# A change to a kernel

A Trainium2 kernel in raw Bass. Each change is traced through the code before it is run; then its result is given, and at the end why.

## The inputs

From the reference program:

~~~python
kernel_name = 'mk_flamingo_gated_d1_seqx_r8_87c24e'
~~~

The reference program's inputs, by name, type and shape:

~~~text
x: float32 [4, 512, 128]
ctx_2048: float32 [4, 77, 256]
mask_BxS2_if0: int32 [4, 77]
g_xattn: float32 [1]
g_ffn: float32 [1]
L0_xattn_W_in: float32 [128, 128]
L0_xattn_b_in: float32 [128]
L0_xattn_g_res: float32 [128]
L0_xattn_g_init: float32 [256]
L0_ffn_norm_gamma: float32 [128]
L0_ffn_slot_norm_gamma: float32 [128]
L0_ffn_slot_embeds: float32 [8, 64, 128]
L0_ffn_w1: float32 [8, 128, 512]
L0_ffn_b1: float32 [8, 512]
L0_ffn_w2: float32 [8, 512, 128]
L0_ffn_b2: float32 [8, 128]
~~~

## The kernel

This version passes the check below. Parts that the changes do not touch are left out, as marked.

~~~python
from contextlib import ExitStack
import numpy as np
import concourse.bass as bass
from concourse import mybir
F32 = mybir.dt.float32
BF16 = mybir.dt.bfloat16
F32R = mybir.dt.float32r
I32 = mybir.dt.int32
ALU = mybir.AluOpType
ACT = mybir.ActivationFunctionType
AX = mybir.AxisListType
P = 128
B, N, D = 4, 512, 128
NT = N // P
PL, DG = 77, 256
E, S = 8, 64
ES = E * S
ET = ES // P
HID = 4 * D
HT = HID // P
BS = B * S
LN_EPS = 1e-5
RMS_EPS = 1e-5
DEPOOL_EPS = 0.001
NORM_FLOOR = 1e-12
VROWS = E * HT + E + 3
V_B2, V_GRES, V_NG, V_SG = E * HT, E * HT + E, E * HT + E + 1, E * HT + E + 2
C_ID = 0
C_DEC = C_ID + P
C_TRI = C_DEC + PL + 1
C_Q = C_TRI + PL
C_BLK = C_Q + 1
C_SEL = C_BLK + B * B
C_ROWS = C_SEL + B
C_GINIT = C_ROWS + D
C_GATES = C_GINIT + D
C_ALL = C_GATES + 2
# ... lines 38 to 52 left out
def flamingo_kernel(nc, x, ctx_in, lens, W_in, b_in, slot_embeds, w1, w2, small, out):
    with ExitStack() as stack:
        def sb(name, shape, dt=F32):
            return stack.enter_context(nc.sbuf_tensor(name, shape, dt))
        def ps(name, shape=(P, 512)):
            return stack.enter_context(nc.psum_tensor(name, list(shape), F32))
        def sem(name):
            return stack.enter_context(nc.semaphore(name))
# ... lines 61 to 63 left out
        x1 = sb("x1", [P, B, N])
# ... lines 65 to 70 left out
        WT = sb("WT", [P, D])
# ... lines 72 to 98 left out
        var1 = sb("var1", [P, B * NT])
        c1 = sb("c1", [P, B * NT])
        stats2 = sb("stats2", [P, NT, 6])
        mv2 = sb("mv2", [P, NT, 2])
        floor2 = sb("floor2", [P, NT])
        var2 = sb("var2", [P, NT])
        c2 = sb("c2", [P, NT])
        ms = sb("ms", [P, B + ET])
        rms = sb("rms", [P, B + ET])
        z1 = sb("z1", [P, NT, D])
        hT = sb("hT", [P, NT, P])
        z = sb("z", [P, NT, D])
        zs = sb("zs", [P, NT, D + 1])
        zT_hi = sb("zT_hi", [P, NT, P], F32R)
        zT_lo = sb("zT_lo", [P, NT, P], F32R)
        cmax = sb("cmax", [P, ES])
        nmD = sb("nmD", [P, ET])
        nm_rows = sb("nm_rows", [P, ES])
        nmC = sb("nmC", [P, NT])
# ... lines 118 to 121 left out
        Dn = sb("Dn", [P, NT, ES])
        C = sb("C", [P, NT, ES])
        CT = sb("CT", [P, B, ET, N])
# ... lines 125 to 131 left out
        pL = [ps(f"pL{i}") for i in range(4)]
# ... lines 133 to 169 left out
        s_dve = sem("s_dve")
        s_var1 = sem("s_var1")
        s_c1 = sem("s_c1")
        s_centred = sem("s_centred")
        z1_ready = sem("z1_ready")
        t_done = sem("t_done")
        t_out = sem("t_out")
        bc_done = sem("bc_done")
        onehot_ready = sem("onehot_ready")
        a2_done = sem("a2_done")
        x1_ready = sem("x1_ready")
        var2_ready = sem("var2_ready")
        c2_ready = sem("c2_ready")
        z_ready = sem("z_ready")
        zlo_ready = sem("zlo_ready")
        snlo_ready = sem("snlo_ready")
        zs_ready = sem("zs_ready")
        logits_done = sem("logits_done")
        max_done = sem("max_done")
        expD_done = sem("expD_done")
        expC_done = sem("expC_done")
        cmax_begun = sem("cmax_begun")
# ... lines 192 to 194 left out
        nm_rows_ready = sem("nm_rows_ready")
        shifted = sem("shifted")
        slotsT_done = sem("slotsT_done")
        slotsT_ready = sem("slotsT_ready")
        s_ones = sem("s_ones")
# ... lines 200 to 210 left out
        sc_ready = sem("sc_ready")
        block = stack.enter_context(nc.Block())
        PER_BATCH = NT + 2
        def t_use(b, k):
            return 2 + PER_BATCH * b + k
        K_HT, K_ZT = 0, NT + 1
        def k_C(i, last):
            return i + (0 if last else 1)
        T2 = t_use(B - 1, NT)
        @block.sync
        def _(sp):
            sp.dma_start(x_sb[:, 0, :], x[0].rearrange("(p t) d -> p (t d)", t=NT)).then_inc(ld_x[0], 16)
            sp.dma_start(cst[:], small).then_inc(ld["small"], 16)
            sp.dma_start(W_sb[:], W_in).then_inc(ld["W"], 16)
            sp.dma_start(slot_raw[:], slot_embeds.rearrange("e s d -> (e s) d").rearrange("(j p) d -> p j d", p=P)).then_inc(ld["slots"], 16)
            for b in range(1, B):
                sp.dma_start(x_sb[:, b, :], x[b].rearrange("(p t) d -> p (t d)", t=NT)).then_inc(ld_x[b], 16)
            for e in range(E):
                sp.dma_start(w1_sb[:, e, :], w1[e]).then_inc(ld_w[e], 16)
                sp.dma_start(w2_sb[:, e, :, :], w2[e].rearrange("(j p) d -> p j d", p=P)).then_inc(ld_w[e], 16)
            for b in range(B):
                sp.wait_ge(y_ready, b + 1)
                sp.dma_start(out[b].rearrange("(p t) d -> p (t d)", t=NT), y_sb[:, b, :]).then_inc(st_y, 16)
            sp.wait_ge(st_y, 16 * B)
        @block.gpsimd
        def _(pool):
            nc.gpsimd.memset(half_neg[:], -0.5).then_inc(s_half, 1)
            nc.gpsimd.iota(iota[:], [[1, N]], base=0, channel_multiplier=0,
                           allow_small_or_imprecise_dtypes=True).then_inc(s_iota, 1)
            nc.gpsimd.memset(ms[:], 1.0).then_inc(s_ms, 1)
            nc.gpsimd.memset(ones_bf[:, 0:PL], 1.0).then_inc(s_bf, 1)
            nc.gpsimd.memset(ones_bf[:, PL:], 0.0).then_inc(s_bf, 1)
            pool.wait_ge(ld["lens"], 16)
            nc.gpsimd.tensor_copy(lens_f[:], lens_i[:]).then_inc(s_lensf, 1)
            pool.wait_ge(ld["small"], 16)
            nc.gpsimd.tensor_copy(blk_bf[:], cst[0:PL, C_BLK:C_BLK + B * B].rearrange("p (b c) -> p b c", b=B)).then_inc(s_bf, 1)
            nc.gpsimd.memset(zs[:, :, D:], 1.0).then_inc(s_ones, 1)
            def pow_half(dst, src, parts, n):
                return nc.gpsimd.tensor_tensor(dst, src, half_neg[0:parts, 0:n], ALU.pow)
            pool.wait_ge(s_half, 1)
            pool.wait_ge(s_var1, 1)
            pow_half(c1[:, 0:NT], var1[:, 0:NT], P, NT).then_inc(s_c1, 1)
            pool.wait_ge(s_ms0, 1)
            pow_half(rms[0:PL, 0:1], ms[0:PL, 0:1], PL, 1).then_inc(s_rms, 1)
            nc.gpsimd.memset(cap[:], float(PL - 1)).then_inc(s_cap, 1)
            pool.wait_ge(s_msr, 1)
            pow_half(rms[:, 1:], ms[:, 1:], P, B + ET - 1).then_inc(s_rms, 1)
            def second_scale(c):
                pool.wait_ge(var2_ready, c + 1)
                pow_half(c2[:], var2[:], P, NT).then_inc(c2_ready, 1)
            second_scale(0)
            pool.wait_ge(s_var1, 2)
            pow_half(c1[:, NT:], var1[:, NT:], P, NT * (B - 1)).then_inc(s_c1, 1)
            def norm1(c):
                tiles = bass.ds(c * NT, NT)
                mean = mv1[:, tiles, 0:1].broadcast_to([P, NT, D])
                nc.gpsimd.tensor_tensor(z1[:], x_sb[:, c, :].rearrange("p (t d) -> p t d", d=D), mean, ALU.subtract).then_inc(s_centred, 1)
                pool.wait_ge(s_centred, c)
                nc.gpsimd.tensor_tensor(z1[:], z1[:], c1[:, tiles].rearrange("p (t a) -> p t a", a=1).broadcast_to([P, NT, D]), ALU.mult).then_inc(z1_ready, 1)
            def keep_z(b):
                pool.wait_ge(logits_done, 4 * b + 1)
                pool.wait_ge(z_ready, b + 1)
                nc.gpsimd.tensor_tensor(zs[:, :, 0:D], z[:], zs[:, :, D:].broadcast_to([P, NT, D]), ALU.mult).then_inc(zs_ready, 1)
            pool.wait_ge(s_c1, 2)
            with pool.Fori(0, B - 1) as b:
                norm1(b + 1)
                keep_z(b)
                second_scale(b + 1)
            keep_z(B - 1)
        @block.scalar
        def _(act):
            act.dma_start(lens_i[:], lens).then_inc(ld["lens"], 16)
            act.dma_start(ctx_sb[:], ctx_in.rearrange("b p d -> p b d")).then_inc(ld["ctx"], 16)
            act.dma_start(patch[PL:PL + 1, :, :], b_in.rearrange("(a c d) -> a c d", a=1, c=1).broadcast_to([1, B, D])).then_inc(ld["bin"], 16)
            act.wait_ge(ld["ctx"], 16)
            for b in range(B):
                if b:
                    act.wait_ge(s_ctxss, b)
                nc.scalar.activation(ctx_sq[:], ctx_sb[:, b, :], ACT.Square, accum_out=ctx_ss[:, b:b + 1]).then_inc(s_ctxss, 1)
            act.wait_ge(ld["slots"], 16)
            for j in range(ET):
                if j:
                    act.wait_ge(s_slotss, j)
                nc.scalar.activation(slot_sq[:], slot_raw[:, j, :], ACT.Square, accum_out=slot_ss[:, j:j + 1]).then_inc(s_slotss, 1)
            act.wait_ge(ld["small"], 16)
            nc.scalar.activation(tanh_g[:], cst[:, C_GATES:C_GATES + 2], ACT.Tanh).then_inc(s_tanh, 1)
            def copy_out(u, dst, bank):
                act.wait_ge(t_done, u + 1)
                nc.scalar.activation(dst, pT[bank][:].rearrange("p (t q) -> p t q", q=P), ACT.Copy).then_inc(t_out, 1)
            def out_hT(c, u, bank):
                act.wait_ge(a2_done, c)
                copy_out(u, hT[:], bank)
            def out_zT(u, bank):
                copy_out(u, zT_hi[:], bank)
            def exp_C(b, i):
                act.wait_ge(max_done, 4 * b + i + 1)
                nc.scalar.activation(C[:, i, :], pL[i][:], ACT.Exp, bias=nmC[:, i:i + 1], accum_out=sumC[:, i:i + 1]).then_inc(expC_done, 1)
            def exp_D(b, i):
                act.wait_ge(shifted, 4 * b + i + 1)
                nc.scalar.activation(Dn[:, i, :], Dn[:, i, :], ACT.Exp).then_inc(expD_done, 1)
            def out_C(b, i, last):
                k = k_C(i, last)
                copy_out(t_use(b, k), CT[:, b, :, i * P:(i + 1) * P], k % 2)
            def out_rows(b):
                act.wait_ge(nmT_done, b + 1)
                nc.scalar.activation(nm_rows[:], pR[:], ACT.Copy).then_inc(nm_rows_ready, 1)
            def out_slotsT(b):
                act.wait_ge(slotsT_done, b + 1)
                nc.scalar.activation(slotsT[:, :, b, :], pM[:].rearrange("p (e s) -> p e s", e=E), ACT.Copy,
                                     scale=cols[:, V_NG:V_NG + 1]).then_inc(slotsT_ready, 1)
            def batch(b, last):
                act.wait_ge(max_done, 4 * b + 1)
                nc.scalar.activation(cmax[:], pL[0][:], ACT.Copy).then_inc(cmax_begun, 1)
                exp_C(b, 0)
                exp_C(b, 1)
                if not last:
                    out_hT(b + 1, t_use(b, K_HT), 0)
                exp_C(b, 2)
                out_C(b, 0, last)
                exp_C(b, 3)
                out_C(b, 1, last)
                out_C(b, 2, last)
                out_rows(b)
                out_C(b, 3, last)
                exp_D(b, 0)
                exp_D(b, 1)
                exp_D(b, 2)
                exp_D(b, 3)
                if not last:
                    out_zT(t_use(b, K_ZT), K_ZT % 2)
                out_slotsT(b)
            copy_out(0, hT[:], 0)
            act.wait_ge(s_depp, 1)
            nc.scalar.activation(depool[:, 0, :], pL[3][0:PL + 1, 0:D], ACT.Copy).then_inc(s_dep0, 1)
            act.wait_ge(s_count, 1)
            for b in range(B):
                nc.scalar.activation(plug_blk[:, b, :], count[:], ACT.Relu, scale=cst[0:B, C_SEL + b:C_SEL + b + 1]).then_inc(s_plug, 1)
            act.wait_ge(s_depp, 2)
            nc.scalar.activation(depool[:, 1:, :], pL[3][0:PL + 1, D:].rearrange("p (b d) -> p b d", d=D), ACT.Copy).then_inc(s_dep, 1)
            act.wait_ge(s_gg, 1)
            act.wait_ge(s_snTp, 1)
            nc.scalar.activation(snT[:], pL[2][:], ACT.Copy, scale=gn_gs[:, 0:1]).then_inc(s_snT, 1)
            act.wait_ge(s_snT, 1)
            nc.scalar.activation(snT_hi[:], snT[:], ACT.Copy).then_inc(s_snT, 1)
            out_zT(1, 1)
            act.wait_ge(s_cols, 1)
            with act.Fori(0, B - 1) as b:
                batch(b, False)
            batch(B - 1, True)
            for e in range(E):
                if e >= 2:
                    act.wait_ge(eoT_done, e - 1)
                for j in range(HT):
                    k = e * HT + j
                    act.wait_ge(h_done, k // 2 + 1)
                    nc.scalar.activation(h[:, e % 2, j, :], pL[(k // 2) % 4][:, (k % 2) * BS:(k % 2 + 1) * BS],
                                         ACT.Gelu, bias=cols[:, k:k + 1]).then_inc(gelu_done, 1)
        @block.vector
        def _(dve):
            steps = [0]
            def step(ins):
                steps[0] += 1
                ins.then_inc(s_dve, 1)
                dve.wait_ge(s_dve, steps[0])
            def mean_var1(b):
                dve.wait_ge(ld_x[b], 16)
                for t in range(NT):
                    last = nc.vector.bn_stats(stats1[:, b * NT + t, :], x_sb[:, b, t * D:(t + 1) * D])
                step(last)
                for t in range(NT):
                    last = nc.vector.bn_aggr(mv1[:, b * NT + t, :], stats1[:, b * NT + t, :])
                step(last)
            def shift_var1(b0, b1_):
                return nc.vector.tensor_scalar(var1[:, b0 * NT:b1_ * NT], mv1[:, b0 * NT:b1_ * NT, 1], 1e-10 / (1 + 1e-5), None, ALU.add)
            def make_onehot(c):
                dve.wait_ge(bc_done, c + 1)
                nc.vector.tensor_scalar(onehot[:], pR[0:PL + 1, :], cst[0:PL + 1, C_Q:C_Q + 1], None, ALU.is_equal).then_inc(onehot_ready, 1)
            def residual1(c):
                dve.wait_ge(a2_done, c + 1)
                nc.vector.scalar_tensor_tensor(x1[:, c, :], pM[:], tanh_g[:, 0:1], x_sb[:, c, :], ALU.mult, ALU.add).then_inc(x1_ready, 1)
            def stats_of_x1(c):
                for t in range(NT):
                    last = nc.vector.bn_stats(stats2[:, t, :], x1[:, c, t * D:(t + 1) * D])
                return last
            def aggregate():
                for t in range(NT):
                    last = nc.vector.bn_aggr(mv2[:, t, :], stats2[:, t, :])
                return last
            def clamp_var2(link):
                k = NORM_FLOOR ** 2 / D
                link(nc.vector.tensor_scalar(floor2[:], mv2[:, :, 1], LN_EPS, k, ALU.add, ALU.mult))
                nc.vector.tensor_tensor(var2[:], mv2[:, :, 1], floor2[:], ALU.max).then_inc(var2_ready, 1)
            def zT_rest(u, bank):
                dve.wait_ge(t_out, u + 1)
                nc.vector.tensor_tensor(zT_lo[:].rearrange("d t q -> d (t q)"), pT[bank][:],
                                        zT_hi[:].bitcast(F32).rearrange("d t q -> d (t q)"), ALU.subtract).then_inc(zlo_ready, 1)
            def norm2(c):
                dve.wait_ge(c2_ready, c + 1)
                if not isinstance(c, int):
                    dve.wait_ge(zs_ready, c)
                for t in range(NT):
                    last = nc.vector.tensor_scalar(z[:, t, :], x1[:, c, t * D:(t + 1) * D], mv2[:, t, 0:1], c2[:, t:t + 1],
                                                   ALU.subtract, ALU.mult)
                last.then_inc(z_ready, 1)
            def norm1(c):
                for t in range(NT):
                    last = nc.vector.tensor_scalar(z1[:, t, :], x_sb[:, c, t * D:(t + 1) * D], mv1[:, c * NT + t, 0:1],
                                                   c1[:, bass.ds(c * NT + t, 1)], ALU.subtract, ALU.mult)
                last.then_inc(z1_ready, 1)
            def scale_patches(b0, b1_):
                for b in range(b0, b1_):
                    last = nc.vector.scalar_tensor_tensor(patch[0:PL, b, :], ctx_sb[:, b, 0:D], rms[0:PL, b:b + 1],
                                                          cst[0:PL, C_GINIT:C_GINIT + D], ALU.mult, ALU.mult)
                last.then_inc(s_patch, 1)
            mean_var1(0)
            shift_var1(0, 1).then_inc(s_var1, 1)
            dve.wait_ge(s_cum, 1)
            step(nc.vector.tensor_scalar(bound_w[:], pR[0:PL, 0:B], 1.0, float(N), ALU.is_lt, ALU.mult))
# ... lines 429 to 458 left out
            last.then_inc(s_slotn, 1)
            nc.vector.tensor_tensor(gn_gs[:], cols[:, V_NG:V_NG + 1], cols[:, V_SG:V_SG + 1], ALU.mult).then_inc(s_gg, 1)
            dve.wait_ge(s_tanh, 1)
            residual1(0)
            dve.wait_ge(x1_ready, 1)
            step(stats_of_x1(0))
            step(aggregate())
# ... lines 466 to 468 left out
            mean_var1(3)
            shift_var1(1, B).then_inc(s_var1, 1)
            dve.wait_ge(s_snT, 2)
            nc.vector.tensor_tensor(snT_lo[:], snT[:], snT_hi[:].bitcast(F32), ALU.subtract).then_inc(snlo_ready, 1)
            zT_rest(1, 1)
            base = steps[0]
            LINKS = 4
            LAST_LINKS = 1
            def batch(b, last_b):
                links = [0]
                def link(ins):
                    links[0] += 1
                    ins.then_inc(s_dve, 1)
                    dve.wait_ge(s_dve, base + LINKS * b + links[0])
                def token_max(i):
                    dve.wait_ge(logits_done, 4 * b + i + 1)
                    return nc.vector.tensor_reduce(nmC[:, i:i + 1], pL[i][:], AX.X, ALU.max, negate=True)
                def slot_max(i):
                    if i == 1:
                        dve.wait_ge(cmax_begun, b + 1)
                    else:
                        dve.wait_ge(max_done, 4 * b + i)
                    return nc.vector.tensor_tensor(cmax[:], cmax[:], pL[i][:], ALU.max)
                token_max(0).then_inc(max_done, 1)
                token_max(1)
                slot_max(1).then_inc(max_done, 1)
                if not last_b:
                    make_onehot(b + 1)
                token_max(2)
                slot_max(2).then_inc(max_done, 1)
                token_max(3)
                slot_max(3).then_inc(max_done, 1)
                if not last_b:
                    residual1(b + 1)
                dve.wait_ge(cmaxT_done, b + 1)
                if not last_b:
                    dve.wait_ge(x1_ready, b + 2)
                nc.vector.tensor_reduce(nmD[:], pR[:].rearrange("p (j n) -> p j n", n=P), AX.X, ALU.max, negate=True).then_inc(nm_ready, 1)
                if not last_b:
                    link(stats_of_x1(b + 1))
                dve.wait_ge(expC_done, 4 * b + NT)
                nc.vector.reciprocal(rC[:, b, :], sumC[:]).then_inc(rC_ready, 1)
                if not last_b:
                    link(aggregate())
                    clamp_var2(link)
                for i in range(NT):
                    dve.wait_ge(nm_rows_ready, b + 1)
                    nc.vector.tensor_tensor(Dn[:, i, :], pL[i][:], nm_rows[:], ALU.add).then_inc(shifted, 1)
                if not last_b:
                    norm2(b + 1)
                    zT_rest(t_use(b, K_ZT), K_ZT % 2)
                dve.wait_ge(slots_done, b + 1)
                nc.vector.reciprocal(rD[:, 0:ET - 1], pM[:, 0:(ET - 1) * (D + 1)].rearrange("p (j d) -> p j d", d=D + 1)[:, :, D])
                link(nc.vector.reciprocal(rD[:, ET - 1:], pR[:, D:D + 1]))
                nc.vector.tensor_tensor(slots_sb[:, 0:ET - 1, :], pM[:, 0:(ET - 1) * (D + 1)].rearrange("p (j d) -> p j d", d=D + 1)[:, :, 0:D],
                                        rD[:, 0:ET - 1].rearrange("p (j a) -> p j a", a=1).broadcast_to([P, ET - 1, D]), ALU.mult)
                nc.vector.tensor_scalar(slots_sb[:, ET - 1, :], pR[:, 0:D], rD[:, ET - 1:], None, ALU.mult).then_inc(slots_out, 1)
                assert links[0] == (LAST_LINKS if last_b else LINKS), links
            with dve.Fori(0, B - 1) as b:
                batch(b, False)
            batch(B - 1, True)
            dve.wait_ge(rC_ready, B)
            nc.vector.tensor_scalar(scC[:], rC[:], tanh_g[:, 1:2], None, ALU.mult).then_inc(sc_ready, 1)
            dve.wait_ge(sc_ready, 1)
            def out_eo(i):
                dve.wait_ge(eo_done, i + 1)
                nc.vector.tensor_copy(eo[:, i, :, :], pT[i % 2][:].rearrange("p (b d) -> p b d", b=B)).then_inc(eo_ready, 1)
            for e in range(E):
# ... lines 537 to 540 left out
                nc.vector.tensor_scalar(eoT[:, :, e * S:(e + 1) * S], bank[:, 0:BS].rearrange("p (b s) -> p b s", b=B),
                                        cols[:, V_B2 + e:V_B2 + e + 1], None, ALU.add).then_inc(eoT_ready, 1)
            out_eo(ET - 1)
            for b in range(B):
# ... lines 545 to 550 left out
        def _(pe):
            mm = nc.tensor.matmul
            pe.wait_ge(ld["small"], 16)
            pe.wait_ge(s_lensf, 1)
            mm(pR[0:PL, 0:B], cst[0:PL, C_TRI:C_TRI + PL], lens_f[:], start=True, stop=True).then_inc(s_cum, 1)
            nc.tensor.transpose(pL[0][:, 0:VROWS], cst[0:VROWS, C_ROWS:C_ROWS + D], cst[0:VROWS, C_ID:C_ID + VROWS]).then_inc(s_colsp, 1)
            pe.wait_ge(ld["W"], 16)
            nc.tensor.transpose(pL[1][:, 0:D], W_sb[:], ident).then_inc(s_WTp, 1)
            def transposes(u, bank, srcs, free):
                if free:
                    pe.wait_ge(t_out, u - 1)
                for k, src in enumerate(srcs):
                    last = nc.tensor.transpose(pT[bank][:, k * P:(k + 1) * P], src, ident)
                last.then_inc(t_done, 1)
            def tr_hT(c, u, bank, free=True):
                pe.wait_ge(z1_ready, c + 1)
                transposes(u, bank, [z1[:, t, :] for t in range(NT)], free)
            def tr_zT(c, u, bank, free=True):
                pe.wait_ge(z_ready, c + 1)
                transposes(u, bank, [z[:, t, :] for t in range(NT)], free)
            def spread_plug(c):
                mm(pR[0:PL + 1, :], ones_bf[:], plug_blk[:, c, :].rearrange("b (p t) -> b t p", t=NT), start=True, stop=True).then_inc(bc_done, 1)
            def residual_sum(c, u):
                pe.wait_ge(t_out, u + 1)
                pe.wait_ge(onehot_ready, c + 1)
                for t in range(NT):
                    mm(pM[:, t * D:(t + 1) * D], hT[:, t, :], WT[:], start=True, stop=False)
                    last = mm(pM[:, t * D:(t + 1) * D], onehot[:, t * P:(t + 1) * P], depool[:, c, :], start=False, stop=True)
                last.then_inc(a2_done, 1)
            def logits(b, i):
                for n, (a, c) in enumerate(((zT_hi, snT_hi), (zT_lo, snT_hi), (zT_hi, snT_lo))):
                    last = mm(pL[i][:], a[:, i, :], c[:], start=(n == 0), stop=(n == 2))
                last.then_inc(logits_done, 1)
            pe.wait_ge(s_bf, 3)
            for b in range(B):
                pe.wait_ge(s_hits, b + 1)
                last = mm(pR[0:B, :], blk_bf[:, b, :], hits[:, b, :], start=(b == 0), stop=(b == B - 1))
            last.then_inc(s_cnt, 1)
            tr_hT(0, 0, 0, False)
            pe.wait_ge(ld["bin"], 16)
            pe.wait_ge(s_patch, 1)
            mm(pL[3][0:PL + 1, 0:D], cst[0:PL + 1, C_DEC:C_DEC + PL + 1], patch[:, 0, :], start=True, stop=True).then_inc(s_depp, 1)
            pe.wait_ge(s_plug, 1)
            spread_plug(0)
# ... lines 595 to 597 left out
            pe.wait_ge(s_patch, 2)
            mm(pL[3][0:PL + 1, D:], cst[0:PL + 1, C_DEC:C_DEC + PL + 1], patch[:, 1:, :].rearrange("p b d -> p (b d)"), start=True, stop=True).then_inc(s_depp, 1)
            pe.wait_ge(s_slotn, 1)
            for j in range(ET):
                last = nc.tensor.transpose(pL[2][:, j * P:(j + 1) * P], slot_n[:, j, :], ident)
            last.then_inc(s_snTp, 1)
            tr_zT(0, 1, 1, False)
            pe.wait_ge(snlo_ready, 1)
            pe.wait_ge(s_dep, 1)
            pe.wait_ge(s_plug, B)
            pe.wait_ge(zlo_ready, 1)
            for i in range(NT):
                logits(0, i)
            pe.wait_ge(s_ones, 1)
            def batch(b, last_b):
                def tr_C(i):
                    k = k_C(i, last_b)
                    pe.wait_ge(expC_done, 4 * b + i + 1)
                    transposes(t_use(b, k), k % 2, [C[:, i, j * P:(j + 1) * P] for j in range(ET)], True)
                def tr_cmax():
                    pe.wait_ge(max_done, 4 * b + NT)
                    for j in range(ET):
                        last = nc.tensor.transpose(pR[:, j * P:(j + 1) * P], cmax[:, j * P:(j + 1) * P], ident)
                    last.then_inc(cmaxT_done, 1)
                def tr_nm():
                    pe.wait_ge(nm_ready, b + 1)
                    for j in range(ET):
                        last = nc.tensor.transpose(pR[:, j * P:(j + 1) * P], nmD[:, j:j + 1].broadcast_to([P, P]), ident)
                    last.then_inc(nmT_done, 1)
                def slots(t):
                    pe.wait_ge(expD_done, 4 * b + t + 1)
                    for j in range(ET):
                        dst = pM[:, j * (D + 1):(j + 1) * (D + 1)] if j < ET - 1 else pR[:, 0:D + 1]
                        last = mm(dst, Dn[:, t, j * P:(j + 1) * P], zs[:, t, :],
                                  start=(t == 0 and j in (0, ET - 1)), stop=(t == NT - 1 and j >= ET - 2))
                    return last
                def tr_slots():
                    pe.wait_ge(slots_out, b + 1)
                    for j in range(ET):
                        last = nc.tensor.transpose(pM[:, j * P:(j + 1) * P], slots_sb[:, j, :], ident)
                    last.then_inc(slotsT_done, 1)
                if not last_b:
                    spread_plug(b + 1)
                    tr_hT(b + 1, t_use(b, K_HT), 0)
                    residual_sum(b + 1, t_use(b, K_HT))
                tr_C(0)
                tr_cmax()
                tr_C(1)
                tr_C(2)
                tr_nm()
                tr_C(3)
                pe.wait_ge(zs_ready, b + 1)
                if not last_b:
                    pe.wait_ge(x1_ready, b + 2)
                else:
                    pe.wait_ge(slotsT_ready, b)
                slots(0)
                slots(1)
                if not last_b:
                    tr_zT(b + 1, t_use(b, K_ZT), K_ZT % 2)
                slots(2)
                slots(3).then_inc(slots_done, 1)
                if not last_b:
                    pe.wait_ge(zlo_ready, b + 2)
                    logits(b + 1, 0)
                    logits(b + 1, 1)
                tr_slots()
                if not last_b:
                    logits(b + 1, 2)
                    logits(b + 1, 3)
            with pe.Fori(0, B - 1) as b:
                batch(b, False)
            batch(B - 1, True)
            def hidden(e):
                pe.wait_ge(ld_w[e], 32)
                for j in range(HT):
                    k = e * HT + j
                    if k % 2 == 0 and k >= 8:
                        pe.wait_ge(gelu_done, k - 6)
                    last = mm(pL[(k // 2) % 4][:, (k % 2) * BS:(k % 2 + 1) * BS], w1_sb[:, e, j * P:(j + 1) * P],
                              slotsT[:, e, :, :].rearrange("d b s -> d (b s)"), start=True, stop=True)
                    if k % 2:
                        last.then_inc(h_done, 1)
            def down(e):
                pe.wait_ge(gelu_done, HT * (e + 1))
                bank = pM if e % 2 == 0 else pR
                if e >= 2:
                    pe.wait_ge(eoT_ready, e - 1)
                for j in range(HT):
                    last = mm(bank[:, 0:BS], w2_sb[:, e, j, :], h[:, e % 2, j, :], start=(j == 0), stop=(j == HT - 1))
                last.then_inc(eoT_done, 1)
            def tr_eo(i):
                pe.wait_ge(eoT_ready, 2 * i + 2)
                if i >= 2:
                    pe.wait_ge(eo_ready, i - 1)
                for b in range(B):
                    last = nc.tensor.transpose(pT[i % 2][:, b * P:(b + 1) * P], eoT[:, b, i * P:(i + 1) * P], ident)
                last.then_inc(eo_done, 1)
# ... lines 696 to 712 left out
_INS = ['x', 'ctx_2048', 'mask_BxS2_if0', 'L0_xattn_W_in', 'L0_xattn_b_in', 'L0_ffn_slot_embeds', 'L0_ffn_w1',
        'L0_ffn_w2', 'small']
def kernel(**inputs):
# ... lines 716 to 731 left out
    for name in _INS:
        a = _np.ascontiguousarray(given[name])
        arrays[f"in_{name}"] = a
        args.append(nc.dram_tensor(f"in_{name}", a.shape, _mybir.dt.from_np(a.dtype), kind="ExternalInput").ap())
    y = nc.dram_tensor("out_y", (B, N, D), F32, kind="ExternalOutput").ap()
# ... lines 737 to 740 left out
~~~

## The check

Each version is built for the chip and then run in the instruction-level simulator with its race detector on. The run must end, and the outputs must be finite and agree with the reference within bounds. A version can fail by a data race, a semaphore race, a deadlock, NaN or inf, wrong values, a read of memory that it has not written, or a refusal by the build. The simulator fills memory that was never written with NaN and refuses most reads of bytes that still belong to an earlier tile.

## Change 1, to the kernel above

~~~diff
--- before.py
+++ after.py
@@ -108,9 +108,10 @@
         z1 = sb("z1", [P, NT, D])
         hT = sb("hT", [P, NT, P])
         z = sb("z", [P, NT, D])
-        zs = sb("zs", [P, NT, D + 1])
+        zs = sb("zs", [P, B, NT, D + 1])
         zT_hi = sb("zT_hi", [P, NT, P], F32R)
         zT_lo = sb("zT_lo", [P, NT, P], F32R)
+        logits0 = sb("logits0", [P, ES])
         cmax = sb("cmax", [P, ES])
         nmD = sb("nmD", [P, ET])
         nm_rows = sb("nm_rows", [P, ES])
@@ -171,6 +172,8 @@
         s_var1 = sem("s_var1")
         s_c1 = sem("s_c1")
         s_centred = sem("s_centred")
+        s_centred2 = sem("s_centred2")
+        shifted0 = sem("shifted0")
         z1_ready = sem("z1_ready")
         t_done = sem("t_done")
         t_out = sem("t_out")
@@ -211,12 +214,17 @@
         sc_ready = sem("sc_ready")
         block = stack.enter_context(nc.Block())
         PER_BATCH = NT + 2
-        def t_use(b, k):
-            return 2 + PER_BATCH * b + k
-        K_HT, K_ZT = 0, NT + 1
-        def k_C(i, last):
-            return i + (0 if last else 1)
-        T2 = t_use(B - 1, NT)
+        def t_of(b, k, after):
+            if after:
+                return 3 + PER_BATCH * b + k, (1 + k) % 2
+            return 3 + PER_BATCH * b - 1 + k, k % 2
+        def t_zT(b, after):
+            return t_of(b, 0, after)
+        def t_hT(b, after):
+            return t_of(b, 1, after)
+        def t_C(b, i, after):
+            return t_of(b, after + i, after)
+        T2 = t_C(B - 1, NT, 0)[0]
         @block.sync
         def _(sp):
             sp.dma_start(x_sb[:, 0, :], x[0].rearrange("(p t) d -> p (t d)", t=NT)).then_inc(ld_x[0], 16)
@@ -244,7 +252,7 @@
             nc.gpsimd.tensor_copy(lens_f[:], lens_i[:]).then_inc(s_lensf, 1)
             pool.wait_ge(ld["small"], 16)
             nc.gpsimd.tensor_copy(blk_bf[:], cst[0:PL, C_BLK:C_BLK + B * B].rearrange("p (b c) -> p b c", b=B)).then_inc(s_bf, 1)
-            nc.gpsimd.memset(zs[:, :, D:], 1.0).then_inc(s_ones, 1)
+            nc.gpsimd.memset(zs[:, :, :, D:], 1.0).then_inc(s_ones, 1)
             def pow_half(dst, src, parts, n):
                 return nc.gpsimd.tensor_tensor(dst, src, half_neg[0:parts, 0:n], ALU.pow)
             pool.wait_ge(s_half, 1)
@@ -258,25 +266,41 @@
             def second_scale(c):
                 pool.wait_ge(var2_ready, c + 1)
                 pow_half(c2[:], var2[:], P, NT).then_inc(c2_ready, 1)
-            second_scale(0)
-            pool.wait_ge(s_var1, 2)
-            pow_half(c1[:, NT:], var1[:, NT:], P, NT * (B - 1)).then_inc(s_c1, 1)
             def norm1(c):
                 tiles = bass.ds(c * NT, NT)
                 mean = mv1[:, tiles, 0:1].broadcast_to([P, NT, D])
                 nc.gpsimd.tensor_tensor(z1[:], x_sb[:, c, :].rearrange("p (t d) -> p t d", d=D), mean, ALU.subtract).then_inc(s_centred, 1)
                 pool.wait_ge(s_centred, c)
                 nc.gpsimd.tensor_tensor(z1[:], z1[:], c1[:, tiles].rearrange("p (t a) -> p t a", a=1).broadcast_to([P, NT, D]), ALU.mult).then_inc(z1_ready, 1)
-            def keep_z(b):
-                pool.wait_ge(logits_done, 4 * b + 1)
-                pool.wait_ge(z_ready, b + 1)
-                nc.gpsimd.tensor_tensor(zs[:, :, 0:D], z[:], zs[:, :, D:].broadcast_to([P, NT, D]), ALU.mult).then_inc(zs_ready, 1)
+            def norm2(c):
+                pool.wait_ge(zlo_ready, c)
+                nc.gpsimd.tensor_tensor(z[:], x1[:, c, :].rearrange("p (t d) -> p t d", d=D), mv2[:, :, 0:1].broadcast_to([P, NT, D]),
+                                        ALU.subtract).then_inc(s_centred2, 1)
+                scale = c2[:].rearrange("p (t a) -> p t a", a=1).broadcast_to([P, NT, D])
+                pool.wait_ge(s_centred2, c)
+                nc.gpsimd.tensor_tensor(zs[:, c, :, 0:D], z[:], scale, ALU.mult).then_inc(zs_ready, 1)
+                nc.gpsimd.tensor_tensor(z[:], z[:], scale, ALU.mult).then_inc(z_ready, 1)
+            def shift0(b):
+                pool.wait_ge(nm_rows_ready, b + 1)
+                nc.gpsimd.tensor_tensor(Dn[:, 0, :], logits0[:], nm_rows[:], ALU.add).then_inc(shifted0, 1)
+            second_scale(0)
+            pool.wait_ge(z_ready, 1)
+            nc.gpsimd.tensor_tensor(zs[:, 0, :, 0:D], z[:], zs[:, 0, :, D:].broadcast_to([P, NT, D]), ALU.mult).then_inc(zs_ready, 1)
+            pool.wait_ge(s_var1, 2)
+            pow_half(c1[:, NT:], var1[:, NT:], P, NT * (B - 1)).then_inc(s_c1, 1)
             pool.wait_ge(s_c1, 2)
-            with pool.Fori(0, B - 1) as b:
-                norm1(b + 1)
-                keep_z(b)
-                second_scale(b + 1)
-            keep_z(B - 1)
+            norm1(1)
+            second_scale(1)
+            pool.wait_ge(c2_ready, 2)
+            norm2(1)
+            with pool.Fori(0, B - 2) as b:
+                norm1(b + 2)
+                shift0(b)
+                second_scale(b + 2)
+                pool.wait_ge(c2_ready, b + 3)
+                norm2(b + 2)
+            shift0(B - 2)
+            shift0(B - 1)
         @block.scalar
         def _(act):
             act.dma_start(lens_i[:], lens).then_inc(ld["lens"], 16)
@@ -297,20 +321,26 @@
             def copy_out(u, dst, bank):
                 act.wait_ge(t_done, u + 1)
                 nc.scalar.activation(dst, pT[bank][:].rearrange("p (t q) -> p t q", q=P), ACT.Copy).then_inc(t_out, 1)
-            def out_hT(c, u, bank):
+            def out_hT(c, use):
                 act.wait_ge(a2_done, c)
-                copy_out(u, hT[:], bank)
-            def out_zT(u, bank):
-                copy_out(u, zT_hi[:], bank)
+                copy_out(use[0], hT[:], use[1])
+            def out_zT(use):
+                copy_out(use[0], zT_hi[:], use[1])
             def exp_C(b, i):
                 act.wait_ge(max_done, 4 * b + i + 1)
                 nc.scalar.activation(C[:, i, :], pL[i][:], ACT.Exp, bias=nmC[:, i:i + 1], accum_out=sumC[:, i:i + 1]).then_inc(expC_done, 1)
             def exp_D(b, i):
-                act.wait_ge(shifted, 4 * b + i + 1)
+                if i == 0:
+                    act.wait_ge(shifted0, b + 1)
+                else:
+                    act.wait_ge(shifted, (NT - 1) * b + i)
                 nc.scalar.activation(Dn[:, i, :], Dn[:, i, :], ACT.Exp).then_inc(expD_done, 1)
-            def out_C(b, i, last):
-                k = k_C(i, last)
-                copy_out(t_use(b, k), CT[:, b, :, i * P:(i + 1) * P], k % 2)
+            def out_C(b, i, after):
+                u, bank = t_C(b, i, after)
+                copy_out(u, CT[:, b, :, i * P:(i + 1) * P], bank)
+            def keep_logits0(b):
+                act.wait_ge(max_done, 4 * b + 1)
+                nc.scalar.activation(logits0[:], pL[0][:], ACT.Copy).then_inc(cmax_begun, 1)
             def out_rows(b):
                 act.wait_ge(nmT_done, b + 1)
                 nc.scalar.activation(nm_rows[:], pR[:], ACT.Copy).then_inc(nm_rows_ready, 1)
@@ -318,26 +348,26 @@
                 act.wait_ge(slotsT_done, b + 1)
                 nc.scalar.activation(slotsT[:, :, b, :], pM[:].rearrange("p (e s) -> p e s", e=E), ACT.Copy,
                                      scale=cols[:, V_NG:V_NG + 1]).then_inc(slotsT_ready, 1)
-            def batch(b, last):
-                act.wait_ge(max_done, 4 * b + 1)
-                nc.scalar.activation(cmax[:], pL[0][:], ACT.Copy).then_inc(cmax_begun, 1)
-                exp_C(b, 0)
+            def batch(b, after):
                 exp_C(b, 1)
-                if not last:
-                    out_hT(b + 1, t_use(b, K_HT), 0)
+                if after:
+                    out_zT(t_zT(b, after))
+                if after > 1:
+                    out_hT(b + 2, t_hT(b, after))
                 exp_C(b, 2)
-                out_C(b, 0, last)
+                out_C(b, 0, after)
                 exp_C(b, 3)
-                out_C(b, 1, last)
-                out_C(b, 2, last)
+                out_C(b, 1, after)
+                out_C(b, 2, after)
                 out_rows(b)
-                out_C(b, 3, last)
+                out_C(b, 3, after)
                 exp_D(b, 0)
                 exp_D(b, 1)
                 exp_D(b, 2)
                 exp_D(b, 3)
-                if not last:
-                    out_zT(t_use(b, K_ZT), K_ZT % 2)
+                if after:
+                    keep_logits0(b + 1)
+                    exp_C(b + 1, 0)
                 out_slotsT(b)
             copy_out(0, hT[:], 0)
             act.wait_ge(s_depp, 1)
@@ -352,11 +382,15 @@
             nc.scalar.activation(snT[:], pL[2][:], ACT.Copy, scale=gn_gs[:, 0:1]).then_inc(s_snT, 1)
             act.wait_ge(s_snT, 1)
             nc.scalar.activation(snT_hi[:], snT[:], ACT.Copy).then_inc(s_snT, 1)
-            out_zT(1, 1)
+            out_zT((1, 1))
             act.wait_ge(s_cols, 1)
-            with act.Fori(0, B - 1) as b:
-                batch(b, False)
-            batch(B - 1, True)
+            out_hT(1, (2, 0))
+            keep_logits0(0)
+            exp_C(0, 0)
+            with act.Fori(0, B - 2) as b:
+                batch(b, 2)
+            batch(B - 2, 1)
+            batch(B - 1, 0)
             for e in range(E):
                 if e >= 2:
                     act.wait_ge(eoT_done, e - 1)
@@ -406,8 +440,6 @@
                                         zT_hi[:].bitcast(F32).rearrange("d t q -> d (t q)"), ALU.subtract).then_inc(zlo_ready, 1)
             def norm2(c):
                 dve.wait_ge(c2_ready, c + 1)
-                if not isinstance(c, int):
-                    dve.wait_ge(zs_ready, c)
                 for t in range(NT):
                     last = nc.vector.tensor_scalar(z[:, t, :], x1[:, c, t * D:(t + 1) * D], mv2[:, t, 0:1], c2[:, t:t + 1],
                                                    ALU.subtract, ALU.mult)
@@ -471,62 +503,72 @@
             dve.wait_ge(s_snT, 2)
             nc.vector.tensor_tensor(snT_lo[:], snT[:], snT_hi[:].bitcast(F32), ALU.subtract).then_inc(snlo_ready, 1)
             zT_rest(1, 1)
+            make_onehot(1)
+            residual1(1)
+            dve.wait_ge(z_ready, 1)
+            dve.wait_ge(x1_ready, 2)
+            step(stats_of_x1(1))
+            step(aggregate())
+            clamp_var2(step)
+            def token_max(b, i):
+                dve.wait_ge(logits_done, 4 * b + i + 1)
+                return nc.vector.tensor_reduce(nmC[:, i:i + 1], pL[i][:], AX.X, ALU.max, negate=True)
+            def slot_max(b, i):
+                if i == 1:
+                    dve.wait_ge(cmax_begun, b + 1)
+                else:
+                    dve.wait_ge(max_done, 4 * b + i)
+                return nc.vector.tensor_tensor(cmax[:], logits0[:] if i == 1 else cmax[:], pL[i][:], ALU.max).then_inc(max_done, 1)
+            def first_maxima(b):
+                token_max(b, 0).then_inc(max_done, 1)
+                token_max(b, 1)
+                slot_max(b, 1)
             base = steps[0]
-            LINKS = 4
-            LAST_LINKS = 1
-            def batch(b, last_b):
+            LINKS = (1, 1, 4)
+            def batch(b, before, after):
                 links = [0]
                 def link(ins):
                     links[0] += 1
                     ins.then_inc(s_dve, 1)
-                    dve.wait_ge(s_dve, base + LINKS * b + links[0])
-                def token_max(i):
-                    dve.wait_ge(logits_done, 4 * b + i + 1)
-                    return nc.vector.tensor_reduce(nmC[:, i:i + 1], pL[i][:], AX.X, ALU.max, negate=True)
-                def slot_max(i):
-                    if i == 1:
-                        dve.wait_ge(cmax_begun, b + 1)
-                    else:
-                        dve.wait_ge(max_done, 4 * b + i)
-                    return nc.vector.tensor_tensor(cmax[:], cmax[:], pL[i][:], ALU.max)
-                token_max(0).then_inc(max_done, 1)
-                token_max(1)
-                slot_max(1).then_inc(max_done, 1)
-                if not last_b:
-                    make_onehot(b + 1)
-                token_max(2)
-                slot_max(2).then_inc(max_done, 1)
-                token_max(3)
-                slot_max(3).then_inc(max_done, 1)
-                if not last_b:
-                    residual1(b + 1)
+                    dve.wait_ge(s_dve, before + links[0])
+                if after > 1:
+                    make_onehot(b + 2)
+                token_max(b, 2)
+                slot_max(b, 2)
+                if after:
+                    zT_rest(*t_zT(b, after))
+                token_max(b, 3)
+                slot_max(b, 3)
+                if after > 1:
+                    residual1(b + 2)
+                    dve.wait_ge(z_ready, b + 2)
+                    dve.wait_ge(x1_ready, b + 3)
                 dve.wait_ge(cmaxT_done, b + 1)
-                if not last_b:
-                    dve.wait_ge(x1_ready, b + 2)
                 nc.vector.tensor_reduce(nmD[:], pR[:].rearrange("p (j n) -> p j n", n=P), AX.X, ALU.max, negate=True).then_inc(nm_ready, 1)
-                if not last_b:
-                    link(stats_of_x1(b + 1))
+                if after > 1:
+                    link(stats_of_x1(b + 2))
                 dve.wait_ge(expC_done, 4 * b + NT)
                 nc.vector.reciprocal(rC[:, b, :], sumC[:]).then_inc(rC_ready, 1)
-                if not last_b:
+                if after > 1:
                     link(aggregate())
                     clamp_var2(link)
-                for i in range(NT):
+                for i in range(1, NT):
                     dve.wait_ge(nm_rows_ready, b + 1)
                     nc.vector.tensor_tensor(Dn[:, i, :], pL[i][:], nm_rows[:], ALU.add).then_inc(shifted, 1)
-                if not last_b:
-                    norm2(b + 1)
-                    zT_rest(t_use(b, K_ZT), K_ZT % 2)
+                if after:
+                    first_maxima(b + 1)
                 dve.wait_ge(slots_done, b + 1)
                 nc.vector.reciprocal(rD[:, 0:ET - 1], pM[:, 0:(ET - 1) * (D + 1)].rearrange("p (j d) -> p j d", d=D + 1)[:, :, D])
                 link(nc.vector.reciprocal(rD[:, ET - 1:], pR[:, D:D + 1]))
                 nc.vector.tensor_tensor(slots_sb[:, 0:ET - 1, :], pM[:, 0:(ET - 1) * (D + 1)].rearrange("p (j d) -> p j d", d=D + 1)[:, :, 0:D],
                                         rD[:, 0:ET - 1].rearrange("p (j a) -> p j a", a=1).broadcast_to([P, ET - 1, D]), ALU.mult)
                 nc.vector.tensor_scalar(slots_sb[:, ET - 1, :], pR[:, 0:D], rD[:, ET - 1:], None, ALU.mult).then_inc(slots_out, 1)
-                assert links[0] == (LAST_LINKS if last_b else LINKS), links
-            with dve.Fori(0, B - 1) as b:
-                batch(b, False)
-            batch(B - 1, True)
+                assert links[0] == LINKS[after], links
+            first_maxima(0)
+            with dve.Fori(0, B - 2) as b:
+                batch(b, base + LINKS[2] * b, 2)
+            batch(B - 2, base + LINKS[2] * (B - 2), 1)
+            batch(B - 1, base + LINKS[2] * (B - 2) + LINKS[1], 0)
             dve.wait_ge(rC_ready, B)
             nc.vector.tensor_scalar(scC[:], rC[:], tanh_g[:, 1:2], None, ALU.mult).then_inc(sc_ready, 1)
             dve.wait_ge(sc_ready, 1)
@@ -562,12 +604,12 @@
                 for k, src in enumerate(srcs):
                     last = nc.tensor.transpose(pT[bank][:, k * P:(k + 1) * P], src, ident)
                 last.then_inc(t_done, 1)
-            def tr_hT(c, u, bank, free=True):
+            def tr_hT(c, use, free=True):
                 pe.wait_ge(z1_ready, c + 1)
-                transposes(u, bank, [z1[:, t, :] for t in range(NT)], free)
-            def tr_zT(c, u, bank, free=True):
+                transposes(*use, [z1[:, t, :] for t in range(NT)], free)
+            def tr_zT(c, use, free=True):
                 pe.wait_ge(z_ready, c + 1)
-                transposes(u, bank, [z[:, t, :] for t in range(NT)], free)
+                transposes(*use, [z[:, t, :] for t in range(NT)], free)
             def spread_plug(c):
                 mm(pR[0:PL + 1, :], ones_bf[:], plug_blk[:, c, :].rearrange("b (p t) -> b t p", t=NT), start=True, stop=True).then_inc(bc_done, 1)
             def residual_sum(c, u):
@@ -578,6 +620,8 @@
                     last = mm(pM[:, t * D:(t + 1) * D], onehot[:, t * P:(t + 1) * P], depool[:, c, :], start=False, stop=True)
                 last.then_inc(a2_done, 1)
             def logits(b, i):
+                if i and not (isinstance(b, int) and b == 0):
+                    pe.wait_ge(shifted, (NT - 1) * (b - 1) + i)
                 for n, (a, c) in enumerate(((zT_hi, snT_hi), (zT_lo, snT_hi), (zT_hi, snT_lo))):
                     last = mm(pL[i][:], a[:, i, :], c[:], start=(n == 0), stop=(n == 2))
                 last.then_inc(logits_done, 1)
@@ -586,7 +630,7 @@
                 pe.wait_ge(s_hits, b + 1)
                 last = mm(pR[0:B, :], blk_bf[:, b, :], hits[:, b, :], start=(b == 0), stop=(b == B - 1))
             last.then_inc(s_cnt, 1)
-            tr_hT(0, 0, 0, False)
+            tr_hT(0, (0, 0), False)
             pe.wait_ge(ld["bin"], 16)
             pe.wait_ge(s_patch, 1)
             mm(pL[3][0:PL + 1, 0:D], cst[0:PL + 1, C_DEC:C_DEC + PL + 1], patch[:, 0, :], start=True, stop=True).then_inc(s_depp, 1)
@@ -601,7 +645,7 @@
             for j in range(ET):
                 last = nc.tensor.transpose(pL[2][:, j * P:(j + 1) * P], slot_n[:, j, :], ident)
             last.then_inc(s_snTp, 1)
-            tr_zT(0, 1, 1, False)
+            tr_zT(0, (1, 1), False)
             pe.wait_ge(snlo_ready, 1)
             pe.wait_ge(s_dep, 1)
             pe.wait_ge(s_plug, B)
@@ -609,11 +653,13 @@
             for i in range(NT):
                 logits(0, i)
             pe.wait_ge(s_ones, 1)
-            def batch(b, last_b):
+            spread_plug(1)
+            tr_hT(1, (2, 0))
+            residual_sum(1, 2)
+            def batch(b, after):
                 def tr_C(i):
-                    k = k_C(i, last_b)
                     pe.wait_ge(expC_done, 4 * b + i + 1)
-                    transposes(t_use(b, k), k % 2, [C[:, i, j * P:(j + 1) * P] for j in range(ET)], True)
+                    transposes(*t_C(b, i, after), [C[:, i, j * P:(j + 1) * P] for j in range(ET)], True)
                 def tr_cmax():
                     pe.wait_ge(max_done, 4 * b + NT)
                     for j in range(ET):
@@ -628,7 +674,7 @@
                     pe.wait_ge(expD_done, 4 * b + t + 1)
                     for j in range(ET):
                         dst = pM[:, j * (D + 1):(j + 1) * (D + 1)] if j < ET - 1 else pR[:, 0:D + 1]
-                        last = mm(dst, Dn[:, t, j * P:(j + 1) * P], zs[:, t, :],
+                        last = mm(dst, Dn[:, t, j * P:(j + 1) * P], zs[:, b, t, :],
                                   start=(t == 0 and j in (0, ET - 1)), stop=(t == NT - 1 and j >= ET - 2))
                     return last
                 def tr_slots():
@@ -636,38 +682,43 @@
                     for j in range(ET):
                         last = nc.tensor.transpose(pM[:, j * P:(j + 1) * P], slots_sb[:, j, :], ident)
                     last.then_inc(slotsT_done, 1)
-                if not last_b:
-                    spread_plug(b + 1)
-                    tr_hT(b + 1, t_use(b, K_HT), 0)
-                    residual_sum(b + 1, t_use(b, K_HT))
+                if after:
+                    tr_zT(b + 1, t_zT(b, after))
+                if after > 1:
+                    spread_plug(b + 2)
+                    tr_hT(b + 2, t_hT(b, after))
+                if after:
+                    pe.wait_ge(zlo_ready, b + 2)
                 tr_C(0)
-                tr_cmax()
+                if after > 1:
+                    residual_sum(b + 2, t_hT(b, after)[0])
                 tr_C(1)
                 tr_C(2)
+                tr_cmax()
+                tr_C(3)
+                if after:
+                    logits(b + 1, 0)
                 tr_nm()
-                tr_C(3)
                 pe.wait_ge(zs_ready, b + 1)
-                if not last_b:
-                    pe.wait_ge(x1_ready, b + 2)
+                if after > 1:
+                    pe.wait_ge(x1_ready, b + 3)
                 else:
                     pe.wait_ge(slotsT_ready, b)
                 slots(0)
                 slots(1)
-                if not last_b:
-                    tr_zT(b + 1, t_use(b, K_ZT), K_ZT % 2)
+                if after:
+                    logits(b + 1, 1)
                 slots(2)
                 slots(3).then_inc(slots_done, 1)
-                if not last_b:
-                    pe.wait_ge(zlo_ready, b + 2)
-                    logits(b + 1, 0)
-                    logits(b + 1, 1)
+                if after:
+                    logits(b + 1, 2)
                 tr_slots()
-                if not last_b:
-                    logits(b + 1, 2)
+                if after:
                     logits(b + 1, 3)
-            with pe.Fori(0, B - 1) as b:
-                batch(b, False)
-            batch(B - 1, True)
+            with pe.Fori(0, B - 2) as b:
+                batch(b, 2)
+            batch(B - 2, 1)
+            batch(B - 1, 0)
             def hidden(e):
                 pe.wait_ge(ld_w[e], 32)
                 for j in range(HT):
~~~

### Trace

1. The hunks, in order.
   - `zs` becomes [P, B, NT, D+1] and `logits0` [P, ES] is new.
   - `s_centred2` and `shifted0` are new semaphores.
   - `t_of`, `t_zT`, `t_hT` and `t_C` replace `t_use` and `k_C`; `T2` is rebuilt.
   - Pool: memset over the 4-D `zs`, new `norm2` and `shift0`, and a loop of B-2 trips with `norm1(1)`/`norm2(1)` ahead of it.
   - ACT: `keep_logits0`, `exp_C(b + 1, 0)` moved to the batch's end, new copy order, `exp_D` waits split.
   - DVE: prologue for c=1, `first_maxima`, `LINKS` tuple, shifts for i=1..3 only, `norm2` only for c=0.
   - PE: `logits` gains a `shifted` wait, new batch order, `zs[:, b, t, :]`.

2. Space and operands. `zs` grows from 2064 to 8256 B and `logits0` adds 2048 B. The full total is partly left out; the large printed tensors (`CT` 32 KiB, `Dn` and `C` 8 KiB each, `x1` 8 KiB) alone stay far from 208 KiB. New Pool operands (`x1`, `mv2`, `c2`, `logits0`, `nm_rows`, `Dn`) are all SBUF, so the ban on PSUM for GpSimd is kept.

3. Transpose numbering. Prologue: u0 hT bank 0, u1 zT bank 1, u2 hT(1) bank 0. Batch 0: zT 3/bank 1, hT 4/0, C 5..8/1,0,1,0. Batch 1: 9..14. Batch 2 (after=1): zT 15/1, C 16..19 with k=1..4, banks 0,1,0,1. Batch 3: `3 + 18 - 1 + k` = 20..23, banks 0,1,0,1. The bank is always u%2 and no use is skipped. `T2` = 24, as before (2+18+4). ACT copies in order zT, hT, C0..C3, and PE transposes in that order. `pe.wait_ge(t_out, u - 1)` covers use u-2.

4. Does DVE still read pT[1] when PE reuses it? `zT_rest` reads bank 1 after ACT's copy, and the next bank-1 use is `tr_C(0)` (u5). `pe.wait_ge(zlo_ready, b + 2)` stands before it. In batch 2, u16 is bank 0 and the same wait precedes it anyway.

5. `z`. `norm2(c)` waits `zlo_ready >= c`, meaning `tr_zT(c-1)` has been consumed. The subtract is followed by `wait_ge(s_centred2, c)`: 1, 2, 3 for c=1, 2, 3, one increment each. The `zs` product only reads `z`; the in-place product follows on Pool. Each Q7 core serves its own 16 partitions of every instruction (the Trainium skill, GPSIMD Engine Reference), so no core overwrites what another has still to read. On the chip, its own order likely settles the rest.

6. `mv2`, `c2`, `var2`. Pool reads `mv2` in `norm2(b+1)`. DVE rewrites it in batch b after `dve.wait_ge(z_ready, b + 2)`, the count `norm2(b+1)` leaves. In the prologue `z_ready` 1 guards DVE's own `norm2(0)` reads. `second_scale(1)` overwrites `c2` after `var2_ready` 2, itself behind that wait. Pool's own `c2` read waits `c2_ready` 2, then b+3. `z_ready` is raised by DVE once and then by Pool, and Pool first waits for 1, so the increments are ordered. The DVE call of `norm2(0)` is in omitted lines.

7. `zs` ones. Pool's first product reads column D with no `s_ones` wait. It waits `z_ready` 1, which `norm2(0)` gives after `c2_ready` 1, a later Pool instruction than the memset. On each core the memset share precedes that pow share, so it is complete. PE waits `s_ones` and `zs_ready` b+1, with counts 1, 2, 3, 4.

8. `z1`, `hT`, `onehot`. `norm1(2)` overwrites `z1`: `var2_ready` 2 comes after `residual1(1)`, hence `tr_hT(1)` is over. `s_centred` goes 1, 2, 3. `out_hT(b+2)` waits `a2_done` b+2. `make_onehot(b+2)` follows `residual1(b+1)` on DVE, which waited `a2_done` b+2.

9. `logits0` and pL[0]. `keep_logits0(b+1)` writes after `exp_D(b,0)` saw `shifted0` b+1, so `shift0(b)` has read; `slot_max(b,1)` read earlier. pL[0] is rewritten by `logits(b+1,0)` with no `shifted` wait. Its batch-b readers are `token_max`, `keep_logits0` and `exp_C(b,0)`, all before `expC_done` 4b+1, waited in `tr_C(0)`. For i>=1 the wait is 3b+i, exactly shift i of batch b; `tr_C(3)` already covers `exp_C`. Test for b=0 in the prologue: the `isinstance` clause skips it; batch 2 gives 3*2+i.

10. `nmC`, `sumC`, `cmax`, `Dn`. `first_maxima(b+1)` runs after DVE waited `expC_done` 4b+4 and `cmaxT_done` b+1, so `nmC` and `cmax` are free. `exp_C(b+1,0)` writes `sumC[:,0]` only after `max_done` 4b+5, later than the `rC` reciprocal. `C[:,0]` was read by `tr_C(0)`, whose copy ACT finished. `shift0(b)` writes `Dn[:,0]` after `nm_rows_ready` b+1, which PE's `tr_nm(b)` precedes, and PE issues that after `slots(3)` of b-1; matmuls complete in program order (the Trainium skill, TensorE: Matmul & The Clock Gate). `nm_rows` is rewritten after both `shifted0` and `shifted` of b-1.

11. pR and pM. `spread_plug(b+2)` follows `tr_slots(b-1)`, which waited `slots_out`. `make_onehot` reads pR, and `tr_cmax` now comes after `residual_sum(b+2)`, which waits `onehot_ready` b+3. `residual_sum` writes pM after `t_out` of hT; ACT made that copy after `out_slotsT(b-1)`. `slots(0)` waits `x1_ready` b+3, or `slotsT_ready` 2 and 3 in the last batches. The `start` flags touch pM and pR only, while the interleaved `logits` go to pL banks.

12. zT buffers. ACT overwrites `zT_hi` after `t_done` of `tr_zT(b+1)`, issued after `logits(b,3)`; `zT_lo` follows `t_out`. Both are free.

13. Is there a cycle? Batch 0:
   - PE: zT(1) needs `z_ready` 2, from `norm2(1)`, from `var2_ready` 2, from the DVE prologue, which needs `a2_done` 2 from PE's prologue.
   - PE needs `zlo_ready` 2: DVE gets there after `bc_done` 3, already issued, and `logits_done` 3.
   - `tr_C(2)` needs exp_C 2, then out_C0, which does not depend on `tr_cmax`. `tr_cmax` needs `max_done` 4, independent of `a2_done` 3.
   - ACT's tail needs `max_done` 5, from `logits(1,0)`, issued before `tr_nm`. DVE's `slot_max(1,1)` needs `logits(1,1)`, behind `slots(1)`, behind `exp_D` already issued, and `cmax_begun` 2.

   Batch 1: zT(2) needs `norm2(2)`, from `var2_ready` 3 in DVE batch 0. Batch 2: zT(3) comes from `var2_ready` 4 in batch 1. Pool ends with shift0(2) and shift0(3). All progress.

14. DVE link counts. after=2: stats, aggregate, floor, rD = 4; after=1 and 0: one each. The bases are base, base+4, base+8, base+9, which match. The prologue's extra `step` calls come before `base`. Whether omitted later lines use `step` cannot be seen.

15. Tail. `hidden(0)` rewrites pL without a wait on readers, but `slots(3)` waited `expD_done` 16, behind every shift and exp.

16. Weighing. No printed line gives a fault. The riskiest new access is `logits(b+1,0)` overwriting pL[0] before the batch's shifts, closed by `shift0` reading `logits0` and by `expC_done` 4b+1. The forecast is a pass, with residual doubt over omitted lines and Pool's unwaited write-after-read on `z`.

Verdict before the run: it passes the check (chance of passing: 88 in 100).

### Result

The version passed the check.

## Why change 1 passed

A near version failed with a data race:

~~~text
PsumBankConflict: PSUM bank conflict (core 0): DVE READ(pT1) and the earlier Activation READ(pT1) both use PSUM bank 5, partitions 0-31, and nothing orders them: the earlier instruction is Activation instruction #33 and engine DVE is only synchronized with Activation instructions through #31.
Prior Instruction I-288 : ACT Activation out=[dt.float32@CT_set:R[Activation_tmp_286][[8192, 128], [512, 4], [1, 128]]] in=[dt.float32@pT1_set:[[512, 128], [1, 512]], 0, 1, 0] func=ActivationFunctionType.Copy  update:S[t_out]++1
[cut]
~~~

From that version to this one:

~~~diff
--- before.py
+++ after.py
@@ -536,4 +536,6 @@
                 token_max(b, 2)
                 slot_max(b, 2)
+                if after:
+                    zT_rest(*t_zT(b, after))
                 token_max(b, 3)
                 slot_max(b, 3)
@@ -551,6 +553,4 @@
                     link(aggregate())
                     clamp_var2(link)
-                if after:
-                    zT_rest(*t_zT(b, after))
                 for i in range(1, NT):
                     dve.wait_ge(nm_rows_ready, b + 1)
@@ -688,4 +688,6 @@
                     spread_plug(b + 2)
                     tr_hT(b + 2, t_hT(b, after))
+                if after:
+                    pe.wait_ge(zlo_ready, b + 2)
                 tr_C(0)
                 if after > 1:
@@ -696,5 +698,4 @@
                 tr_C(3)
                 if after:
-                    pe.wait_ge(zlo_ready, b + 2)
                     logits(b + 1, 0)
                 tr_nm()
~~~

The place most easily broken is PSUM bank pT[1]. `tr_zT(b + 1, ...)` fills it, ACT copies it, and DVE must read it again in `zT_rest` before C's transposes reuse it. In batch 0, zT is use 3 and C0 to C3 are uses 5 to 8, so uses 5 and 7 share its bank. `pe.wait_ge(t_out, u - 1)` waits only for ACT's copy. DVE's read is covered by `pe.wait_ge(zlo_ready, b + 2)`, which now stands before `tr_C(0)`.

The near version had that wait before `logits(b + 1, 0)`, and `zT_rest` after `dve.wait_ge(expC_done, 4 * b + NT)`. DVE was then ordered only through `exp_C(b, 3)`, likely #31. Two ACT instructions later is `out_C(b, 2)`, likely #33: it writes CT from pT1, as the message prints, beside DVE's read. By the code, `out_C(b, 0)` precedes `exp_C(b, 3)` on ACT, so in the looped batches C0 had already replaced z's transpose; wrong `zT_lo` would follow (not run).

Moving only PE's wait would close a cycle (not run): `tr_C(0)` on `zT_rest`, that on `exp_C(b, 3)`, that behind `out_C(b, 0)`.

The rule that different engines' accesses to one bank and quadrant, reads included, need ordering comes from the message and the Trainium skill's PSUM page.

The trace in hindsight. The forecast was right. Step 4 decided it: it names bank 1, use 5 and the `zlo_ready` wait before `tr_C(0)`. Step 13 shows that this wait forms no cycle, because DVE reaches `zT_rest` after `bc_done` 3 and `logits_done` 3. The bank numbers, link bases and semaphore counts agree on recount. Step 16 ranks `logits(b+1,0)` on pL[0] as the riskiest access, while the near run broke on pT[1]. Step 2 rested on left-out tensors for the space total; the build settles that. The pass also settles step 14's doubt about omitted lines that might use `step`, and step 6's unseen call of `norm2(0)`, for the simulator. The pass does not settle step 16's doubt about Pool's overwrite of `z` for the chip.

To carry over. When a rotating PSUM bank has two readers on different engines and a change reorders its uses, check that the writer's wait before the next use of that bank covers the second reader too, and that this reader is reached without needing the blocked writer.
